# Gated edge-aggregating graph layer followed by masked graph attention

A Trainium2 kernel in raw Bass, and a series of changes to it. Each change is traced through the code, then its result is given.

Each node's neighbours are found eight at a time on the vector engine with `max` and `match_replace`; Pool gathers their rows of `T` into the 24 slots of `rows`, the vector engine multiplies them by the node features and builds one-hot rows in `hot`, and the tensor engine accumulates the products in `ps_agg`. After three rounds per tile (the A edges), nodes are sorted by degree and capped B rounds, then a runtime leftover loop, take the remaining edges. A GRU update, a layer norm, masked attention with a softmax, and a second layer norm follow on the tensor, scalar, vector and Pool engines. Every PSUM tensor fills one bank of 512 fp32 columns. Semaphore counts order the engines: for the A and B edges `edge_ready` counts vector writes and `hot_free` counts finished matmuls plus 4, and the small gate buffers carry an extra wait in most A rounds and in the leftover loop.

## The inputs

The reference program's inputs, by name, type and shape:

~~~text
x: float32 [512, 128]
adj: int32 [512, 512]
L0_gnn_edge_table: float32 [262144, 128]
L0_gnn_w_ih: float32 [384, 128]
L0_gnn_w_hh: float32 [384, 128]
L0_gnn_b_ih: float32 [384]
L0_gnn_b_hh: float32 [384]
L1_gnn_W: float32 [128, 128]
L1_gnn_a: float32 [256, 1]
~~~

## The kernel

This version passes the check below.

~~~python
from contextlib import ExitStack
import concourse.bass as bass
from concourse import mybir
F32 = mybir.dt.float32
BF16 = mybir.dt.bfloat16
I32 = mybir.dt.int32
U32 = mybir.dt.uint32
ALU = mybir.AluOpType
ACT = mybir.ActivationFunctionType
P = 128
TOP = 8
CAPS = (24, 12, 8, 4)
ROUNDS = 3
FIRST = ROUNDS * TOP
RING = FIRST
HOTS = 4
EPS = 1e-5
MASKED = -9e16
LEAST = -3e38
def resgnn_kernel(nc, x, xT, adj, adjT, T, w_ihT, w_hhT, b_ihT, b_hhT, W, WT, aT, out):
    N, H = x.shape
    TILES = N // P
    assert H == P and TILES == len(CAPS) and T.shape[0] == N * N
    B_ROUNDS = [(t, min(TOP, CAPS[t] - k), k == 0) for t in range(TILES) for k in range(0, CAPS[t], TOP)]
    NB = len(B_ROUNDS)
    B_FROM = [sum(n for _, n, _ in B_ROUNDS[:b]) for b in range(NB + 1)]
    B_LAST = [max(b for b in range(NB) if B_ROUNDS[b][0] == t) for t in range(TILES)]
    B_FIRST = [min(b for b in range(NB) if B_ROUNDS[b][0] == t) for t in range(TILES)]
    S_KEYS = [(n, n + 2) for n in (2 * t + B_FIRST[t] - t for t in range(TILES))]
    A_SLOTS = TILES * FIRST
    B_SLOTS = B_FROM[-1]
    with ExitStack() as ctx:
        def sb(name, shape, dt=F32):
            return ctx.enter_context(nc.sbuf_tensor(name, shape, dt))
        def sem(name):
            return ctx.enter_context(nc.semaphore(name))
        def bank(name):
            return ctx.enter_context(nc.psum_tensor(name, [P, 512], F32))
        ident = sb("ident", [P, P])
        ones = sb("ones", [P, P])
        zeros = sb("zeros", [P, 512], BF16)
        node_key = sb("node_key", [P, N])
        row_off = sb("row_off", [P, TILES])
        neg_half = sb("neg_half", [P, TILES])
        gate_in = sb("gate_in", [P, 1])
        gate_out = sb("gate_out", [P, 1])
        dve_gate = sb("dve_gate", [P, 2])
        x_j = sb("x_j", [P, TILES, H])
        adj_j = sb("adj_j", [P, TILES, N], I32)
        adj_i = sb("adj_i", [P, TILES, N], I32)
        x_t = sb("x_t", [P, N])
        w_ih = sb("w_ih", [P, 3 * H])
        w_hh = sb("w_hh", [P, 3 * H])
        b_ih = sb("b_ih", [P, 3])
        b_hh = sb("b_hh", [P, 3])
        w_att = sb("w_att", [P, H])
        w_att_t = sb("w_att_t", [P, H])
        a_att = sb("a_att", [P, 2])
        key = sb("key", [P, N])
        top = sb("top", [P, ROUNDS, TOP])
        idx = sb("idx", [P, ROUNDS, TOP], U32)
        rows = sb("rows", [P, RING, H])
        hot = sb("hot", [P, HOTS, N])
        deg = sb("deg", [P, TILES])
        order_key = sb("order_key", [P, TILES])
        diag = sb("diag", [P, TILES, P])
        rank = sb("rank", [P, TILES])
        rank_key = sb("rank_key", [P, TILES])
        counted = sb("counted", [P, TILES, N])
        perm = sb("perm", [P, TILES, N])
        facts = sb("facts", [P, TILES, 3])
        s_facts = sb("s_facts", [P, TILES, 3])
        s_idx = sb("s_idx", [P, TILES], U32)
        s_adj = sb("s_adj", [P, TILES, N], I32)
        s_x = sb("s_x", [P, TILES, H])
        s_key = sb("s_key", [P, TILES, N])
        s_top = sb("s_top", [P, NB, TOP])
        s_row = sb("s_row", [P, NB, TOP], U32)
        left_f = sb("left_f", [P, TILES])
        left = sb("left", [P, TILES], I32)
        c_top = sb("c_top", [P, TOP])
        c_idx = sb("c_idx", [P, TOP], U32)
        b_rz = sb("b_rz", [P, 2])
        b_hn = sb("b_hn", [P, 1])
        agg = sb("agg", [P, N])
        hn_half = sb("hn_half", [P, N])
        th_r = sb("th_r", [P, N])
        th_z = sb("th_z", [P, N])
        n_in = sb("n_in", [P, N])
        n_gate = sb("n_gate", [P, N])
        diff = sb("diff", [P, N])
        plus = sb("plus", [P, N])
        y_t = sb("y_t", [P, N])
        stats = sb("stats", [P, TILES, 6])
        moments = sb("moments", [P, TILES, 2])
        var_eps = sb("var_eps", [P, TILES])
        rstd = sb("rstd", [P, TILES])
        stats2 = sb("stats2", [P, TILES, 6])
        moments2 = sb("moments2", [P, TILES, 2])
        var_eps2 = sb("var_eps2", [P, TILES])
        rstd2 = sb("rstd2", [P, TILES])
        x1 = sb("x1", [P, TILES, H])
        x1_t = sb("x1_t", [P, N])
        att = sb("att", [P, 2])
        att2_all = sb("att2_all", [P, P])
        bound = sb("bound", [P, TILES, N])
        e_new = sb("e_new", [P, TILES, H])
        src = sb("src", [P, TILES])
        score = sb("score", [P, TILES, N])
        leaky = sb("leaky", [P, TILES, N])
        masked = sb("masked", [P, TILES, N])
        top_score = sb("top_score", [P, TILES])
        neg_top = sb("neg_top", [P, TILES])
        prob = sb("prob", [P, TILES, N])
        prob_sum = sb("prob_sum", [P, TILES])
        inv_sum = sb("inv_sum", [P, TILES])
        prob_t = sb("prob_t", [P, TILES, TILES, P])
        relu = sb("relu", [P, TILES, H])
        y2 = sb("y2", [P, TILES, H])
        out_sb = sb("out_sb", [P, TILES, H])
        ps_agg, ps_r, ps_z, ps_n, ps_h, ps_a, ps_b, ps_c = (
            bank(f"ps_{n}") for n in ("agg", "r", "z", "n", "h", "a", "b", "c"))
        PROB_BANKS = (ps_n, ps_h)
        OUT_BANKS = (ps_agg, ps_a, ps_b, ps_c)
        adj_in, x_in, adj_i_in, gru_in, att_in = (
            sem(n) for n in ("adj_in", "x_in", "adj_i_in", "gru_in", "att_in"))
        consts_ready = sem("consts_ready")
        ident_zero = sem("ident_zero")
        pool_gated = sem("pool_gated")
        dve_gated = sem("dve_gated")
        c_pool_gated = [sem(f"c_pool_gated{t}") for t in range(TILES)]
        c_dve_gated = [sem(f"c_dve_gated{t}") for t in range(TILES)]
        key_ready = sem("key_ready")
        top_ready = sem("top_ready")
        idx_ready = sem("idx_ready")
        gathered = [sem(f"gathered{s}") for s in range(RING)]
        edge_ready = sem("edge_ready")
        hot_free = sem("hot_free")
        deg_ready = sem("deg_ready")
        order_ready = sem("order_ready")
        diag_ready = sem("diag_ready")
        order_spread = sem("order_spread")
        rank_ready = sem("rank_ready")
        rank_key_ready = sem("rank_key_ready")
        facts_ready = sem("facts_ready")
        facts_sorted = sem("facts_sorted")
        s_facts_ready = sem("s_facts_ready")
        s_idx_ready = sem("s_idx_ready")
        left_f_ready = sem("left_f_ready")
        left_ready = sem("left_ready")
        s_in = sem("s_in")
        s_key_ready = sem("s_key_ready")
        s_top_ready = sem("s_top_ready")
        s_row_ready = sem("s_row_ready")
        c_key_ready = [sem(f"c_key_ready{t}") for t in range(TILES)]
        c_top_ready = [sem(f"c_top_ready{t}") for t in range(TILES)]
        c_idx_ready = [sem(f"c_idx_ready{t}") for t in range(TILES)]
        c_gathered = [sem(f"c_gathered{t}") for t in range(TILES)]
        c_edge_ready = [sem(f"c_edge_ready{t}") for t in range(TILES)]
        c_hot_free = [sem(f"c_hot_free{t}") for t in range(TILES)]
        bias_sum = sem("bias_sum")
        bias_ready = sem("bias_ready")
        hh_done = sem("hh_done")
        att_done = sem("att_done")
        att_ready = sem("att_ready")
        att_all_ready = sem("att_all_ready")
        hn_ready = sem("hn_ready")
        bound_ready = sem("bound_ready")
        agg_done = sem("agg_done")
        agg_copied = sem("agg_copied")
        gates_done = sem("gates_done")
        tanh_r = sem("tanh_r")
        tanh_z = sem("tanh_z")
        n_mul = sem("n_mul")
        n_sum = sem("n_sum")
        n_ready = sem("n_ready")
        mix = sem("mix")
        y_ready = sem("y_ready")
        y_turned = sem("y_turned")
        stats_ready = sem("stats_ready")
        moments_ready = sem("moments_ready")
        var_ready = sem("var_ready")
        rstd_ready = sem("rstd_ready")
        x1_ready = sem("x1_ready")
        x1_turned = sem("x1_turned")
        x1_t_ready = sem("x1_t_ready")
        src_done = sem("src_done")
        tgt_done = sem("tgt_done")
        e_done = sem("e_done")
        src_ready = sem("src_ready")
        e_ready = sem("e_ready")
        score_ready = sem("score_ready")
        leaky_ready = sem("leaky_ready")
        top_score_ready = sem("top_score_ready")
        neg_top_ready = sem("neg_top_ready")
        prob_ready = sem("prob_ready")
        prob_turned = sem("prob_turned")
        prob_t_ready = sem("prob_t_ready")
        inv_ready = sem("inv_ready")
        mixed = sem("mixed")
        relu_ready = sem("relu_ready")
        y2_ready = sem("y2_ready")
        stats2_ready = sem("stats2_ready")
        moments2_ready = sem("moments2_ready")
        var2_ready = sem("var2_ready")
        rstd2_ready = sem("rstd2_ready")
        out_ready = sem("out_ready")
        stored = sem("stored")
        block = ctx.enter_context(nc.Block())
        @block.sync
        def _(sp):
            sp.dma_start(adj_j[:, :, :], adjT.rearrange("(p c) i -> p c i", c=TILES)).then_inc(adj_in, 16)
            sp.dma_start(x_j[:, :, :], x.rearrange("(p c) h -> p c h", c=TILES)).then_inc(x_in, 16)
            for to, of in ((x_t, xT), (w_ih, w_ihT), (w_hh, w_hhT), (b_ih, b_ihT), (b_hh, b_hhT)):
                sp.dma_start(to[:, :], of).then_inc(gru_in, 16)
            for to, of in ((w_att, W), (w_att_t, WT), (a_att, aT)):
                sp.dma_start(to[:, :], of).then_inc(att_in, 16)
            sp.dma_start(adj_i[:, :, :], adj.rearrange("(c p) j -> p c j", p=P)).then_inc(adj_i_in, 16)
            out_v = out.rearrange("(c p) h -> c p h", p=P)
            for t in range(TILES):
                sp.wait_ge(out_ready, t + 1)
                sp.dma_start(out_v[t], out_sb[:, t, :]).then_inc(stored, 16)
            sp.wait_ge(stored, 16 * TILES)
        @block.gpsimd
        def _(pool):
            pool.iota(node_key[:, :], [[N, N]], base=N, channel_multiplier=0,
                      allow_small_or_imprecise_dtypes=True).then_inc(consts_ready, 1)
            pool.iota(row_off[:, :], [[1, TILES]], base=-N, channel_multiplier=TILES,
                      allow_small_or_imprecise_dtypes=True).then_inc(consts_ready, 1)
            pool.memset(ones[:, :], 1.0).then_inc(consts_ready, 1)
            pool.memset(zeros[:, :], 0.0).then_inc(consts_ready, 1)
            pool.memset(neg_half[:, :], -0.5).then_inc(consts_ready, 1)
            pool.memset(gate_in[:, :], 0.0).then_inc(consts_ready, 1)
            pool.memset(gate_out[:, :], 0.0).then_inc(pool_gated, 1)
            pool.memset(ident[:, :], 0.0).then_inc(ident_zero, 1)
            pool.wait_ge(ident_zero, 1)
            pool.affine_select(out=ident[:, :], in_=ident[:, :], compare_op=ALU.not_equal, fill=1.0, base=0,
                               pattern=[[-1, P]], channel_multiplier=1).then_inc(consts_ready, 1)
            def gate(passed, before):
                pool.wait_ge(passed, before)
                return pool.tensor_tensor(gate_out[:, :], gate_in[:, :], gate_in[:, :], ALU.mult)
            def gather(to, table, at):
                return pool.indirect_dma_start(to, None, table, bass.IndirectOffsetOnAxis(ap=at, axis=0))
            def gather_a(r):
                for k in range(TOP):
                    gather(rows[:, r * TOP + k, :], T, idx[:, r, k:k + 1]).then_inc(gathered[r * TOP + k], 16)
            pool.wait_ge(consts_ready, 7)
            with pool.Fori(0, TILES - 1) as c:
                for r in range(ROUNDS):
                    pool.wait_ge(idx_ready, c * ROUNDS + (r + 1))
                    gate(pool_gated, c * ROUNDS + (r + 1)).then_inc(pool_gated, 1)
                    gather_a(r)
            for r in range(ROUNDS):
                if r == ROUNDS - 1:
                    pool.wait_ge(s_idx_ready, 1)
                    for t in range(TILES):
                        gather(s_adj[:, t, :], adjT, s_idx[:, t:t + 1]).then_inc(s_in, 16)
                        gather(s_x[:, t, :], x, s_idx[:, t:t + 1]).then_inc(s_in, 16)
                pool.wait_ge(idx_ready, (TILES - 1) * ROUNDS + r + 1)
                gather_a(r)
            for b, (t, n, _) in enumerate(B_ROUNDS):
                pool.wait_ge(s_row_ready, b + 1)
                pool.wait_ge(hot_free, HOTS + A_SLOTS + B_FROM[b] + n - RING)
                for k in range(n):
                    s = (B_FROM[b] + k) % RING
                    gather(rows[:, s, :], T, s_row[:, b, k:k + 1]).then_inc(gathered[s], 16)
            pool.wait_ge(left_ready, 1)
            for t in range(TILES):
                n_left = pool.value_load(left[0:1, t:t + 1], min_val=0, max_val=N)
                with pool.If(n_left > 0):
                    pool.wait_ge(pool_gated, (TILES - 1) * ROUNDS + 1)
                    pool.memset(gate_out[:, :], 0.0).then_inc(c_pool_gated[t], TOP)
                    with pool.Fori(0, n_left, TOP) as i:
                        pool.wait_ge(c_idx_ready[t], i + TOP)
                        gate(c_pool_gated[t], i + TOP).then_inc(c_pool_gated[t], TOP)
                        for k in range(TOP):
                            gather(rows[:, k, :], T, c_idx[:, k:k + 1]).then_inc(c_gathered[t], 16)
            pool.wait_ge(var_ready, 1)
            pool.tensor_tensor(rstd[:, :], var_eps[:, :], neg_half[:, :], ALU.pow).then_inc(rstd_ready, 1)
            for t in range(TILES):
                pool.wait_ge(var2_ready, t + 1)
                pool.tensor_tensor(rstd2[:, t:t + 1], var_eps2[:, t:t + 1], neg_half[:, t:t + 1],
                                   ALU.pow).then_inc(rstd2_ready, 1)
        @block.vector
        def _(dve):
            def gate(passed, before):
                dve.wait_ge(passed, before)
                return dve.tensor_copy(dve_gate[:, 1:2], dve_gate[:, 0:1])
            def times_key(to, adjacency):
                return dve.scalar_tensor_tensor(out=to, in0=adjacency, scalar=0.0, in1=node_key[:, :],
                                                op0=ALU.not_equal, op1=ALU.mult)
            def row_index(to, of, offset):
                return dve.tensor_scalar(to, of, offset, 0.0, ALU.add, ALU.max)
            def build_key(c, first=False):
                if not first:
                    dve.wait_ge(key_ready, c * (ROUNDS + 1))
                times_key(key[:, :], adj_j[:, c, :]).then_inc(key_ready, 1)
            def find_a(c, r, done=None):
                if done is not None:
                    dve.wait_ge(edge_ready, done)
                dve.wait_ge(key_ready, c * (ROUNDS + 1) + (r + 1))
                gate(dve_gated, c * ROUNDS + (r + 1)).then_inc(dve_gated, 1)
                dve.max(top[:, r, :], key[:, :]).then_inc(top_ready, 1)
                dve.wait_ge(top_ready, c * ROUNDS + (r + 1))
                row_index(idx[:, r, :], top[:, r, :], row_off[:, bass.ds(c, 1)]).then_inc(idx_ready, 1)
                if r < ROUNDS - 1:
                    dve.match_replace(key[:, :], top[:, r, :], key[:, :], 0.0).then_inc(key_ready, 1)
                else:
                    dve.tensor_copy(facts[:, bass.ds(c, 1), 1:2].rearrange("p c f -> p (c f)"), top[:, r, TOP - 1:TOP]).then_inc(key_ready, 1)
            def edge(slot, hot_slot, free, arrived, key_of, adjacency, features):
                dve.wait_ge(hot_free, free)
                dve.scalar_tensor_tensor(out=hot[:, hot_slot, :], in0=node_key[:, :], scalar=key_of, in1=adjacency,
                                         op0=ALU.is_equal, op1=ALU.mult).then_inc(edge_ready, 1)
                dve.wait_ge(gathered[slot], arrived)
                dve.tensor_tensor(rows[:, slot, :], rows[:, slot, :], features, ALU.mult).then_inc(edge_ready, 1)
            def edges_a(c, r):
                for k in range(TOP):
                    slot = r * TOP + k
                    edge(slot, slot % HOTS, c * FIRST + (slot + 1), c * 16 + 16,
                         top[:, r, k:k + 1], adj_j[:, c, :], x_j[:, c, :])
            dve.memset(dve_gate[:, :], 0.0).then_inc(dve_gated, 1)
            dve.wait_ge(consts_ready, 7)
            dve.wait_ge(adj_in, 16)
            build_key(0, first=True)
            find_a(0, 0)
            find_a(0, 1)
            for c in range(TILES):
                dve.scalar_tensor_tensor(out=counted[:, c, :], in0=adj_j[:, c, :], scalar=0.0, in1=node_key[:, :],
                                         op0=ALU.not_equal, op1=ALU.min,
                                         accum_out=deg[:, c:c + 1]).then_inc(deg_ready, 1)
            dve.wait_ge(deg_ready, TILES)
            dve.scalar_tensor_tensor(out=order_key[:, :], in0=deg[:, :], scalar=float(N), in1=row_off[:, :],
                                     op0=ALU.mult, op1=ALU.add).then_inc(order_ready, 1)
            dve.tensor_copy(facts[:, :, 0], row_off[:, :]).then_inc(facts_ready, 1)
            dve.tensor_copy(facts[:, :, 2], deg[:, :]).then_inc(facts_ready, 1)
            dve.wait_ge(order_ready, 1)
            for c in range(TILES):
                dve.tensor_scalar(diag[:, c, :], ident[:, :], order_key[:, c:c + 1], None,
                                  ALU.mult).then_inc(diag_ready, 1)
            dve.wait_ge(order_spread, 1)
            for c in range(TILES):
                dve.tensor_scalar(counted[:, c, :], ps_a[:, :], order_key[:, c:c + 1], 0.0, ALU.is_gt, ALU.add,
                                  accum_out=rank[:, c:c + 1]).then_inc(rank_ready, 1)
            dve.wait_ge(rank_ready, TILES)
            dve.tensor_scalar(rank_key[:, :], rank[:, :], float(N), float(N), ALU.mult,
                              ALU.add).then_inc(rank_key_ready, 1)
            dve.wait_ge(rank_key_ready, 1)
            for c in range(TILES):
                dve.tensor_scalar(perm[:, c, :], node_key[:, :], rank_key[:, c:c + 1], None,
                                  ALU.is_equal).then_inc(facts_ready, 1)
            dve.wait_ge(x_in, 16)
            with dve.Fori(0, TILES - 1) as c:
                done = c * (2 * FIRST)
                edges_a(c, 0)
                find_a(c, 2, done + 2 * TOP)
                edges_a(c, 1)
                build_key(c + 1)
                find_a(c + 1, 0, done + 4 * TOP)
                edges_a(c, 2)
                find_a(c + 1, 1, done + 6 * TOP)
            def build_s_key(t):
                times_key(s_key[:, t, :], s_adj[:, t, :]).then_inc(s_key_ready, 1)
                dve.wait_ge(s_key_ready, S_KEYS[t][0] + 1)
                dve.scalar_tensor_tensor(out=s_key[:, t, :], in0=s_key[:, t, :], scalar=s_facts[:, t, 1:2],
                                         in1=s_key[:, t, :], op0=ALU.is_lt, op1=ALU.mult).then_inc(s_key_ready, 1)
            def find_b(b):
                t, n, first = B_ROUNDS[b]
                if first:
                    build_s_key(t)
                dve.wait_ge(s_key_ready, S_KEYS[t][1] + (b - B_FIRST[t]))
                dve.max(s_top[:, b, :], s_key[:, t, :]).then_inc(s_top_ready, 1)
                dve.wait_ge(s_top_ready, b + 1)
                row_index(s_row[:, b, :], s_top[:, b, :], s_facts[:, t, 0:1]).then_inc(s_row_ready, 1)
                if b != B_LAST[t]:
                    dve.match_replace(s_key[:, t, :], s_top[:, b, :], s_key[:, t, :], 0.0).then_inc(s_key_ready, 1)
            def edges_b(b):
                t, n, _ = B_ROUNDS[b]
                for k in range(n):
                    g = A_SLOTS + B_FROM[b] + k
                    edge(g % RING, g % HOTS, g + 1, 16 * (g // RING + 1),
                         s_top[:, b, k:k + 1], s_adj[:, t, :], s_x[:, t, :])
            last = TILES - 1
            edges_a(last, 0)
            find_a(last, 2, last * (2 * FIRST) + 2 * TOP)
            dve.wait_ge(facts_sorted, 1)
            dve.tensor_copy(s_facts[:, :, :], ps_b[:, 0:TILES * 3].rearrange("p (t f) -> p t f", f=3)).then_inc(
                s_facts_ready, 1)
            dve.wait_ge(s_facts_ready, 1)
            dve.tensor_scalar(s_idx[:, :], s_facts[:, :, 0], float(N), None, ALU.add).then_inc(s_idx_ready, 1)
            for t in range(TILES):
                dve.tensor_scalar(left_f[:, t:t + 1], s_facts[:, t, 2:3], -float(FIRST + CAPS[t]), 0.0, ALU.add,
                                  ALU.max).then_inc(left_f_ready, 1)
            dve.wait_ge(left_f_ready, TILES)
            dve.tensor_copy(left[:, :], left_f[:, :]).then_inc(left_ready, 1)
            edges_a(last, 1)
            dve.wait_ge(s_in, 32 * TILES)
            find_b(0)
            find_b(1)
            edges_a(last, 2)
            for b in range(NB):
                if b + 2 < NB:
                    find_b(b + 2)
                edges_b(b)
            dve.wait_ge(left_ready, 1)
            for t in range(TILES):
                n_left = dve.value_load(left[0:1, t:t + 1], min_val=0, max_val=N)
                with dve.If(n_left > 0):
                    dve.wait_ge(dve_gated, TILES * ROUNDS + 1)
                    dve.memset(dve_gate[:, :], 0.0).then_inc(c_dve_gated[t], TOP)
                    final = s_top[:, B_LAST[t], B_ROUNDS[B_LAST[t]][1] - 1:B_ROUNDS[B_LAST[t]][1]]
                    times_key(s_key[:, t, :], s_adj[:, t, :]).then_inc(c_key_ready[t], 1)
                    dve.wait_ge(c_key_ready[t], 1)
                    dve.scalar_tensor_tensor(out=s_key[:, t, :], in0=s_key[:, t, :], scalar=final,
                                             in1=s_key[:, t, :], op0=ALU.is_lt,
                                             op1=ALU.mult).then_inc(c_key_ready[t], TOP - 1)
                    dve.wait_ge(hot_free, A_SLOTS + B_SLOTS + HOTS)
                    with dve.Fori(0, n_left, TOP) as i:
                        dve.wait_ge(c_key_ready[t], i + TOP)
                        gate(c_dve_gated[t], i + TOP).then_inc(c_dve_gated[t], TOP)
                        dve.max(c_top[:, :], s_key[:, t, :]).then_inc(c_top_ready[t], TOP)
                        dve.wait_ge(c_top_ready[t], i + TOP)
                        row_index(c_idx[:, :], c_top[:, :], s_facts[:, t, 0:1]).then_inc(c_idx_ready[t], TOP)
                        dve.match_replace(s_key[:, t, :], c_top[:, :], s_key[:, t, :], 0.0).then_inc(
                            c_key_ready[t], TOP)
                        dve.wait_ge(c_gathered[t], i * 16 + 16 * TOP)
                        for k in range(TOP):
                            if k >= HOTS:
                                dve.wait_ge(c_hot_free[t], i + (k - HOTS + 1))
                            dve.scalar_tensor_tensor(out=hot[:, k % HOTS, :], in0=node_key[:, :],
                                                     scalar=c_top[:, k:k + 1], in1=s_adj[:, t, :],
                                                     op0=ALU.is_equal, op1=ALU.mult).then_inc(c_edge_ready[t], 1)
                            dve.tensor_tensor(rows[:, k, :], rows[:, k, :], s_x[:, t, :],
                                              ALU.mult).then_inc(c_edge_ready[t], 1)
                        dve.wait_ge(c_hot_free[t], i + TOP)
            dve.wait_ge(tanh_r, 1)
            dve.wait_ge(hn_ready, 1)
            dve.scalar_tensor_tensor(out=n_in[:, :], in0=th_r[:, :], scalar=1.0, in1=hn_half[:, :],
                                     op0=ALU.add, op1=ALU.mult).then_inc(n_mul, 1)
            dve.wait_ge(n_mul, 1)
            dve.wait_ge(gates_done, 3)
            dve.tensor_tensor(n_in[:, :], n_in[:, :], ps_n[:, :], ALU.add).then_inc(n_sum, 1)
            dve.wait_ge(n_ready, 1)
            dve.tensor_tensor(diff[:, :], x_t[:, :], n_gate[:, :], ALU.subtract).then_inc(mix, 1)
            dve.tensor_tensor(plus[:, :], x_t[:, :], n_gate[:, :], ALU.add).then_inc(mix, 1)
            dve.wait_ge(tanh_z, 1)
            dve.wait_ge(mix, 1)
            dve.scalar_tensor_tensor(out=diff[:, :], in0=th_z[:, :], scalar=1.0, in1=diff[:, :],
                                     op0=ALU.add, op1=ALU.mult).then_inc(mix, 1)
            dve.wait_ge(mix, 3)
            dve.scalar_tensor_tensor(out=y_t[:, :], in0=diff[:, :], scalar=0.5, in1=plus[:, :],
                                     op0=ALU.mult, op1=ALU.add).then_inc(y_ready, 1)
            dve.wait_ge(y_turned, TILES)
            for t in range(TILES):
                dve.bn_stats(stats[:, t, :], ps_a[:, t * P:(t + 1) * P]).then_inc(stats_ready, 1)
            for t in range(TILES):
                dve.wait_ge(stats_ready, t + 1)
                dve.bn_aggr(moments[:, t, :], stats[:, t, :]).then_inc(moments_ready, 1)
            dve.wait_ge(moments_ready, TILES)
            dve.tensor_scalar(var_eps[:, :], moments[:, :, 1], EPS, None, ALU.add).then_inc(var_ready, 1)
            dve.wait_ge(rstd_ready, 1)
            for t in range(TILES):
                dve.tensor_scalar(x1[:, t, :], ps_a[:, t * P:(t + 1) * P], moments[:, t, 0:1], rstd[:, t:t + 1],
                                  ALU.subtract, ALU.mult).then_inc(x1_ready, 1)
            for t in range(TILES):
                dve.wait_ge(score_ready, t + 1)
                dve.scalar_tensor_tensor(out=leaky[:, t, :], in0=score[:, t, :], scalar=0.01, in1=score[:, t, :],
                                         op0=ALU.mult, op1=ALU.max).then_inc(leaky_ready, 1)
                dve.wait_ge(leaky_ready, t + 1)
                dve.tensor_tensor_reduce(out=masked[:, t, :], in0=leaky[:, t, :], in1=bound[:, t, :], scale=1.0,
                                         scalar=LEAST, op0=ALU.add, op1=ALU.max,
                                         accum_out=top_score[:, t:t + 1]).then_inc(top_score_ready, 1)
                dve.wait_ge(top_score_ready, t + 1)
                dve.tensor_scalar(neg_top[:, t:t + 1], top_score[:, t:t + 1], -1.0, None,
                                  ALU.mult).then_inc(neg_top_ready, 1)
            def finish(t):
                dve.wait_ge(relu_ready, t + 1)
                dve.tensor_tensor(y2[:, t, :], relu[:, t, :], x1[:, t, :], ALU.add).then_inc(y2_ready, 1)
                dve.wait_ge(y2_ready, t + 1)
                dve.bn_stats(stats2[:, t, :], y2[:, t, :]).then_inc(stats2_ready, 1)
                dve.wait_ge(stats2_ready, t + 1)
                dve.bn_aggr(moments2[:, t, :], stats2[:, t, :]).then_inc(moments2_ready, 1)
                dve.wait_ge(moments2_ready, t + 1)
                dve.tensor_scalar(var_eps2[:, t:t + 1], moments2[:, t, 1:2], EPS, None, ALU.add).then_inc(
                    var2_ready, 1)
                dve.wait_ge(rstd2_ready, t + 1)
                dve.tensor_scalar(out_sb[:, t, :], y2[:, t, :], moments2[:, t, 0:1], rstd2[:, t:t + 1],
                                  ALU.subtract, ALU.mult).then_inc(out_ready, 1)
            for t in range(TILES + 1):
                if t < TILES:
                    dve.wait_ge(prob_turned, t + 1)
                    dve.tensor_copy(prob_t[:, t, :, :].rearrange("p c i -> p (c i)"),
                                    PROB_BANKS[t % 2][:, :]).then_inc(prob_t_ready, 1)
                    dve.wait_ge(prob_ready, t + 1)
                    dve.reciprocal(inv_sum[:, t:t + 1], prob_sum[:, t:t + 1]).then_inc(inv_ready, 1)
                if t >= 1:
                    finish(t - 1)
        @block.scalar
        def _(act):
            act.wait_ge(gru_in, 16 * 5)
            for g in range(2):
                act.activation(b_rz[:, g:g + 1], b_ih[:, g:g + 1], ACT.Identity,
                               bias=b_hh[:, g:g + 1]).then_inc(bias_sum, 1)
            act.wait_ge(bias_sum, 2)
            act.mul(b_rz[:, :], b_rz[:, :], 0.5).then_inc(bias_ready, 1)
            act.mul(b_hn[:, :], b_hh[:, 2:3], 0.5).then_inc(bias_ready, 1)
            act.wait_ge(hh_done, 1)
            act.wait_ge(bias_ready, 2)
            act.activation(hn_half[:, :], ps_h[:, :], ACT.Identity, bias=b_hn[:, 0:1], scale=0.5).then_inc(hn_ready, 1)
            act.wait_ge(att_done, 1)
            act.copy(att[:, :], ps_c[:, 0:2]).then_inc(att_ready, 1)
            act.wait_ge(consts_ready, 7)
            act.wait_ge(att_ready, 1)
            act.mul(att2_all[:, :], ones[:, :], att[:, 1:2]).then_inc(att_all_ready, 1)
            act.wait_ge(adj_i_in, 16)
            for t in range(TILES):
                act.activation(bound[:, t, :], adj_i[:, t, :], ACT.Relu).then_inc(bound_ready, 1)
                act.wait_ge(bound_ready, 3 * t + 1)
                act.activation(bound[:, t, :], bound[:, t, :], ACT.Sign).then_inc(bound_ready, 1)
                act.wait_ge(bound_ready, 3 * t + 2)
                act.activation(bound[:, t, :], bound[:, t, :], ACT.Copy, scale=-MASKED,
                               bias=MASKED).then_inc(bound_ready, 1)
            act.wait_ge(agg_done, 1)
            act.copy(agg[:, :], ps_agg[:, :]).then_inc(agg_copied, 1)
            act.wait_ge(gates_done, 1)
            act.activation(th_r[:, :], ps_r[:, :], ACT.Tanh, bias=b_rz[:, 0:1], scale=0.5).then_inc(tanh_r, 1)
            act.wait_ge(gates_done, 2)
            act.activation(th_z[:, :], ps_z[:, :], ACT.Tanh, bias=b_rz[:, 1:2], scale=0.5).then_inc(tanh_z, 1)
            act.wait_ge(n_sum, 1)
            act.activation(n_gate[:, :], n_in[:, :], ACT.Tanh, bias=b_ih[:, 2:3]).then_inc(n_ready, 1)
            act.wait_ge(x1_turned, TILES)
            act.copy(x1_t[:, :], ps_b[:, :]).then_inc(x1_t_ready, 1)
            act.wait_ge(src_done, 1)
            act.copy(src[:, :], ps_c[:, 0:TILES]).then_inc(src_ready, 1)
            act.wait_ge(src_ready, 1)
            act.wait_ge(tgt_done, 1)
            for t in range(TILES):
                act.activation(score[:, t, :], ps_z[:, :], ACT.Identity, bias=src[:, t:t + 1]).then_inc(score_ready, 1)
            act.wait_ge(e_done, 1)
            act.copy(e_new[:, :, :].rearrange("p t h -> p (t h)"), ps_r[:, :]).then_inc(e_ready, 1)
            for t in range(TILES):
                act.wait_ge(neg_top_ready, t + 1)
                act.activation(prob[:, t, :], masked[:, t, :], ACT.Exp, bias=neg_top[:, t:t + 1],
                               accum_out=prob_sum[:, t:t + 1]).then_inc(prob_ready, 1)
            for t in range(TILES):
                act.wait_ge(mixed, t + 1)
                act.wait_ge(inv_ready, t + 1)
                act.activation(relu[:, t, :], OUT_BANKS[t][:, 0:H], ACT.Relu,
                               scale=inv_sum[:, t:t + 1]).then_inc(relu_ready, 1)
        @block.tensor
        def _(pe):
            pe.wait_ge(consts_ready, 7)
            pe.matmul(ps_agg[:, :], zeros[:, 0:P], zeros[:, :], start=True, stop=False,
                      skip_group_check=True).then_inc(hot_free, HOTS)
            pe.wait_ge(gru_in, 16 * 5)
            pe.matmul(ps_h[:, :], w_hh[:, 2 * H:3 * H], x_t[:, :], start=True, stop=True).then_inc(hh_done, 1)
            pe.wait_ge(att_in, 16 * 3)
            pe.matmul(ps_c[:, 0:2], w_att[:, :], a_att[:, :], start=True, stop=True).then_inc(att_done, 1)
            for c in range(TILES):
                pe.wait_ge(diag_ready, c + 1)
                spread = pe.matmul(ps_a[:, c * P:(c + 1) * P], ones[:, :], diag[:, c, :], start=True, stop=True)
            spread.then_inc(order_spread, 1)
            for g, bank_of in enumerate((ps_r, ps_z)):
                pe.matmul(bank_of[:, :], w_hh[:, g * H:(g + 1) * H], x_t[:, :], start=True, stop=False,
                          skip_group_check=True)
            def add_edge(slot, hot_slot, ready):
                pe.wait_ge(edge_ready, ready)
                pe.matmul(ps_agg[:, :], rows[:, slot, :], hot[:, hot_slot, :], start=False, stop=False,
                          skip_group_check=True).then_inc(hot_free, 1)
            with pe.Fori(0, TILES - 1) as c:
                for s in range(FIRST):
                    add_edge(s, s % HOTS, c * (2 * FIRST) + (2 * s + 2))
            for s in range(FIRST):
                g = (TILES - 1) * FIRST + s
                if s == TOP:
                    pe.wait_ge(facts_ready, 2 + TILES)
                    pe.wait_ge(key_ready, TILES * (ROUNDS + 1))
                    for t in range(TILES):
                        for c in range(TILES):
                            turned = pe.matmul(ps_b[:, 3 * t:3 * t + 3], perm[:, c, t * P:(t + 1) * P],
                                               facts[:, c, :], start=(c == 0), stop=(c == TILES - 1))
                    turned.then_inc(facts_sorted, 1)
                add_edge(s, g % HOTS, 2 * g + 2)
            for n in range(B_SLOTS):
                g = A_SLOTS + n
                add_edge(g % RING, g % HOTS, 2 * g + 2)
            pe.wait_ge(left_ready, 1)
            for t in range(TILES):
                n_left = pe.value_load(left[0:1, t:t + 1], min_val=0, max_val=N)
                with pe.If(n_left > 0):
                    with pe.Fori(0, n_left, TOP) as i:
                        for k in range(TOP):
                            pe.wait_ge(c_edge_ready[t], i * 2 + (2 * k + 2))
                            pe.matmul(ps_agg[:, :], rows[:, k, :], hot[:, k % HOTS, :], start=False, stop=False,
                                      skip_group_check=True).then_inc(c_hot_free[t], 1)
            pe.matmul(ps_agg[:, :], zeros[:, 0:P], zeros[:, :], start=False, stop=True,
                      skip_group_check=True).then_inc(agg_done, 1)
            pe.wait_ge(agg_copied, 1)
            for g, bank_of in enumerate((ps_r, ps_z)):
                pe.matmul(bank_of[:, :], w_ih[:, g * H:(g + 1) * H], agg[:, :], start=False, stop=True,
                          skip_group_check=True).then_inc(gates_done, 1)
            pe.matmul(ps_n[:, :], w_ih[:, 2 * H:3 * H], agg[:, :], start=True, stop=True).then_inc(gates_done, 1)
            pe.wait_ge(y_ready, 1)
            for t in range(TILES):
                pe.transpose(ps_a[:, t * P:(t + 1) * P], y_t[:, t * P:(t + 1) * P], ident[:, :]).then_inc(y_turned, 1)
            for t in range(TILES):
                pe.wait_ge(x1_ready, t + 1)
                pe.transpose(ps_b[:, t * P:(t + 1) * P], x1[:, t, :], ident[:, :]).then_inc(x1_turned, 1)
            pe.wait_ge(x1_t_ready, 1)
            for t in range(TILES):
                source = pe.matmul(ps_c[:, t:t + 1], x1_t[:, t * P:(t + 1) * P], att[:, 0:1], start=True, stop=True)
            source.then_inc(src_done, 1)
            pe.wait_ge(att_all_ready, 1)
            pe.matmul(ps_z[:, :], att2_all[:, :], x1_t[:, :], start=True, stop=True).then_inc(tgt_done, 1)
            for t in range(TILES):
                made = pe.matmul(ps_r[:, t * P:(t + 1) * P], x1_t[:, t * P:(t + 1) * P], w_att_t[:, :],
                                 start=True, stop=True)
            made.then_inc(e_done, 1)
            def mix_values(t):
                pe.wait_ge(prob_t_ready, t + 1)
                for c in range(TILES):
                    made = pe.matmul(OUT_BANKS[t][:, 0:H], prob_t[:, t, c, :], e_new[:, c, :],
                                     start=(c == 0), stop=(c == TILES - 1))
                made.then_inc(mixed, 1)
            pe.wait_ge(e_ready, 1)
            for t in range(TILES):
                pe.wait_ge(prob_ready, t + 1)
                if t >= 2:
                    pe.wait_ge(prob_t_ready, t - 1)
                for c in range(TILES):
                    turned = pe.transpose(PROB_BANKS[t % 2][:, c * P:(c + 1) * P], prob[:, t, c * P:(c + 1) * P],
                                          ident[:, :])
                turned.then_inc(prob_turned, 1)
                if t >= 1:
                    mix_values(t - 1)
            mix_values(TILES - 1)
def kernel(x, adj, L0_gnn_edge_table, L0_gnn_w_ih, L0_gnn_w_hh, L0_gnn_b_ih, L0_gnn_b_hh, L1_gnn_W, L1_gnn_a):
    import numpy as np
    import concourse.bacc as bacc
    from concourse.bass_utils import run_bass_kernel_spmd
    x, adj = np.asarray(x), np.asarray(adj)
    w, a = np.asarray(L1_gnn_W), np.asarray(L1_gnn_a)
    H = x.shape[1]
    laid = {
        "x": x,
        "xT": x.T,
        "adj": adj,
        "adjT": adj.T,
        "T": np.asarray(L0_gnn_edge_table),
        "w_ihT": np.asarray(L0_gnn_w_ih).T,
        "w_hhT": np.asarray(L0_gnn_w_hh).T,
        "b_ihT": np.asarray(L0_gnn_b_ih).reshape(3, H).T,
        "b_hhT": np.asarray(L0_gnn_b_hh).reshape(3, H).T,
        "W": w,
        "WT": w.T,
        "aT": a.reshape(2, H).T,
    }
    nc = bacc.Bacc("TRN2", target_bir_lowering=False, num_devices=1)
    arrays, args = {}, {}
    for name, value in laid.items():
        value = np.ascontiguousarray(value)
        arrays[f"in_{name}"] = value
        args[name] = nc.dram_tensor(f"in_{name}", value.shape, mybir.dt.from_np(value.dtype),
                                    kind="ExternalInput").ap()
    args["out"] = nc.dram_tensor("out_x", x.shape, F32, kind="ExternalOutput").ap()
    resgnn_kernel(nc, **args)
    return run_bass_kernel_spmd(nc, [arrays], core_ids=[0]).results[0]["out_x"]
~~~

## The check

Each version is built for the chip and then run in the instruction-level simulator with its race detector on. The run must end, and the outputs must be finite and agree with the reference within bounds. A version can fail by a data race (a PSUM bank conflict among them), a semaphore race, a deadlock, NaN or inf, wrong values, a read of memory that it has not written, or a refusal by the build. The simulator fills memory that was never written with NaN and refuses most reads of bytes that still belong to an earlier tile.

## Change 1, to the kernel above

This one passes the check and is taken as given; a later change starts from it.

~~~diff
--- before.py
+++ after.py
@@ -231,7 +231,7 @@
             pool.memset(zeros[:, :], 0.0).then_inc(consts_ready, 1)
             pool.memset(neg_half[:, :], -0.5).then_inc(consts_ready, 1)
             pool.memset(gate_in[:, :], 0.0).then_inc(consts_ready, 1)
-            pool.memset(gate_out[:, :], 0.0).then_inc(pool_gated, 1)
+            pool.memset(gate_out[:, 0:1], 0.0).then_inc(pool_gated, 1)
             pool.memset(ident[:, :], 0.0).then_inc(ident_zero, 1)
             pool.wait_ge(ident_zero, 1)
             pool.affine_select(out=ident[:, :], in_=ident[:, :], compare_op=ALU.not_equal, fill=1.0, base=0,
~~~

## Change 2, on top of change 1

~~~diff
--- before.py
+++ after.py
@@ -43,8 +43,8 @@
         row_off = sb("row_off", [P, TILES])
         neg_half = sb("neg_half", [P, TILES])
         gate_in = sb("gate_in", [P, 1])
-        gate_out = sb("gate_out", [P, 1])
-        dve_gate = sb("dve_gate", [P, 2])
+        gate_out = sb("gate_out", [P, 1 + TILES])
+        dve_gate = sb("dve_gate", [P, 2 + TILES])
         x_j = sb("x_j", [P, TILES, H])
         adj_j = sb("adj_j", [P, TILES, N], I32)
         adj_i = sb("adj_i", [P, TILES, N], I32)
@@ -236,9 +236,9 @@
             pool.wait_ge(ident_zero, 1)
             pool.affine_select(out=ident[:, :], in_=ident[:, :], compare_op=ALU.not_equal, fill=1.0, base=0,
                                pattern=[[-1, P]], channel_multiplier=1).then_inc(consts_ready, 1)
-            def gate(passed, before):
+            def gate(passed, before, place=0):
                 pool.wait_ge(passed, before)
-                return pool.tensor_tensor(gate_out[:, :], gate_in[:, :], gate_in[:, :], ALU.mult)
+                return pool.tensor_tensor(gate_out[:, place:place + 1], gate_in[:, :], gate_in[:, :], ALU.mult)
             def gather(to, table, at):
                 return pool.indirect_dma_start(to, None, table, bass.IndirectOffsetOnAxis(ap=at, axis=0))
             def gather_a(r):
@@ -268,11 +268,10 @@
             for t in range(TILES):
                 n_left = pool.value_load(left[0:1, t:t + 1], min_val=0, max_val=N)
                 with pool.If(n_left > 0):
-                    pool.wait_ge(pool_gated, (TILES - 1) * ROUNDS + 1)
-                    pool.memset(gate_out[:, :], 0.0).then_inc(c_pool_gated[t], TOP)
+                    pool.memset(gate_out[:, 1 + t:2 + t], 0.0).then_inc(c_pool_gated[t], TOP)
                     with pool.Fori(0, n_left, TOP) as i:
                         pool.wait_ge(c_idx_ready[t], i + TOP)
-                        gate(c_pool_gated[t], i + TOP).then_inc(c_pool_gated[t], TOP)
+                        gate(c_pool_gated[t], i + TOP, 1 + t).then_inc(c_pool_gated[t], TOP)
                         for k in range(TOP):
                             gather(rows[:, k, :], T, c_idx[:, k:k + 1]).then_inc(c_gathered[t], 16)
             pool.wait_ge(var_ready, 1)
@@ -283,9 +282,9 @@
                                    ALU.pow).then_inc(rstd2_ready, 1)
         @block.vector
         def _(dve):
-            def gate(passed, before):
+            def gate(passed, before, place=0):
                 dve.wait_ge(passed, before)
-                return dve.tensor_copy(dve_gate[:, 1:2], dve_gate[:, 0:1])
+                return dve.tensor_copy(dve_gate[:, 1 + place:2 + place], dve_gate[:, 0:1])
             def times_key(to, adjacency):
                 return dve.scalar_tensor_tensor(out=to, in0=adjacency, scalar=0.0, in1=node_key[:, :],
                                                 op0=ALU.not_equal, op1=ALU.mult)
@@ -318,7 +317,7 @@
                     slot = r * TOP + k
                     edge(slot, slot % HOTS, c * FIRST + (slot + 1), c * 16 + 16,
                          top[:, r, k:k + 1], adj_j[:, c, :], x_j[:, c, :])
-            dve.memset(dve_gate[:, :], 0.0).then_inc(dve_gated, 1)
+            dve.memset(dve_gate[:, 0:2], 0.0).then_inc(dve_gated, 1)
             dve.wait_ge(consts_ready, 7)
             dve.wait_ge(adj_in, 16)
             build_key(0, first=True)
@@ -405,8 +404,7 @@
             for t in range(TILES):
                 n_left = dve.value_load(left[0:1, t:t + 1], min_val=0, max_val=N)
                 with dve.If(n_left > 0):
-                    dve.wait_ge(dve_gated, TILES * ROUNDS + 1)
-                    dve.memset(dve_gate[:, :], 0.0).then_inc(c_dve_gated[t], TOP)
+                    dve.memset(dve_gate[:, 2 + t:3 + t], 0.0).then_inc(c_dve_gated[t], TOP)
                     final = s_top[:, B_LAST[t], B_ROUNDS[B_LAST[t]][1] - 1:B_ROUNDS[B_LAST[t]][1]]
                     times_key(s_key[:, t, :], s_adj[:, t, :]).then_inc(c_key_ready[t], 1)
                     dve.wait_ge(c_key_ready[t], 1)
~~~

Both gate buffers gain a column per tile, the leftover sections clear only that column without their former waits, and only Pool's `gate` call passes a `place`. Two things are to be checked: whether each leftover write of `dve_gate[:, 1:2]` is ordered after the earlier `gate` writes there, and whether each write of `gate_out[:, 1 + t:2 + t]` is ordered after that column's `memset`.

The leftover `gate(c_dve_gated[t], i + TOP)` takes `place=0`, so it writes `dve_gate[:, 1:2]`, as every `gate` in `find_a` does. The last of those stands in `find_a(last, 2)`. After it the vector engine runs `dve.max`, awaits its `top_ready` count, and then does all the B-round work. The awaited count is raised by `dve.max`, which comes after that `gate`, so the wait covers the `gate` write too. Inside a leftover loop each `gate` adds 8 and the next waits for 8 more. Between two tiles the wait on the last `dve.max`, which comes after the last `gate`, covers that `gate` write. The writes are ordered.

`gate_out` has 5 columns. In the version it starts from the opening `memset` names column 0, and the A-round `gate` calls write column 0. Column `1 + t` therefore belongs to tile `t` alone, and its `memset` has no earlier access to follow. It raises `c_pool_gated[t]` to 8; the `gate` at `i` = 0 waits for 8, at `i` = 8 for 16. Each write follows the one before it.

Verdict: it passes the check.

Result: the version passed the check.

## Change 3, to the kernel above

~~~diff
--- before.py
+++ after.py
@@ -121,7 +121,6 @@
         ps_agg, ps_r, ps_z, ps_n, ps_h, ps_a, ps_b, ps_c = (
             bank(f"ps_{n}") for n in ("agg", "r", "z", "n", "h", "a", "b", "c"))
         PROB_BANKS = (ps_n, ps_h)
-        OUT_BANKS = (ps_agg, ps_a, ps_b, ps_c)
         adj_in, x_in, adj_i_in, gru_in, att_in = (
             sem(n) for n in ("adj_in", "x_in", "adj_i_in", "gru_in", "att_in"))
         consts_ready = sem("consts_ready")
@@ -260,7 +259,7 @@
                 gather_a(r)
             for b, (t, n, _) in enumerate(B_ROUNDS):
                 pool.wait_ge(s_row_ready, b + 1)
-                pool.wait_ge(hot_free, HOTS + A_SLOTS + B_FROM[b] + n - RING)
+                pool.wait_ge(edge_ready, 2 * (A_SLOTS + B_FROM[b] + n - RING))
                 for k in range(n):
                     s = (B_FROM[b] + k) % RING
                     gather(rows[:, s, :], T, s_row[:, b, k:k + 1]).then_inc(gathered[s], 16)
@@ -449,8 +448,8 @@
             dve.wait_ge(mix, 3)
             dve.scalar_tensor_tensor(out=y_t[:, :], in0=diff[:, :], scalar=0.5, in1=plus[:, :],
                                      op0=ALU.mult, op1=ALU.add).then_inc(y_ready, 1)
-            dve.wait_ge(y_turned, TILES)
-            for t in range(TILES):
+            for t in range(TILES):
+                dve.wait_ge(y_turned, t + 1)
                 dve.bn_stats(stats[:, t, :], ps_a[:, t * P:(t + 1) * P]).then_inc(stats_ready, 1)
             for t in range(TILES):
                 dve.wait_ge(stats_ready, t + 1)
@@ -527,8 +526,9 @@
             act.activation(th_z[:, :], ps_z[:, :], ACT.Tanh, bias=b_rz[:, 1:2], scale=0.5).then_inc(tanh_z, 1)
             act.wait_ge(n_sum, 1)
             act.activation(n_gate[:, :], n_in[:, :], ACT.Tanh, bias=b_ih[:, 2:3]).then_inc(n_ready, 1)
-            act.wait_ge(x1_turned, TILES)
-            act.copy(x1_t[:, :], ps_b[:, :]).then_inc(x1_t_ready, 1)
+            for t in range(TILES):
+                act.wait_ge(x1_turned, t + 1)
+                act.copy(x1_t[:, t * P:(t + 1) * P], ps_b[:, t * P:(t + 1) * P]).then_inc(x1_t_ready, 1)
             act.wait_ge(src_done, 1)
             act.copy(src[:, :], ps_c[:, 0:TILES]).then_inc(src_ready, 1)
             act.wait_ge(src_ready, 1)
@@ -544,7 +544,7 @@
             for t in range(TILES):
                 act.wait_ge(mixed, t + 1)
                 act.wait_ge(inv_ready, t + 1)
-                act.activation(relu[:, t, :], OUT_BANKS[t][:, 0:H], ACT.Relu,
+                act.activation(relu[:, t, :], ps_agg[:, t * P:(t + 1) * P], ACT.Relu,
                                scale=inv_sum[:, t:t + 1]).then_inc(relu_ready, 1)
         @block.tensor
         def _(pe):
@@ -605,7 +605,7 @@
             for t in range(TILES):
                 pe.wait_ge(x1_ready, t + 1)
                 pe.transpose(ps_b[:, t * P:(t + 1) * P], x1[:, t, :], ident[:, :]).then_inc(x1_turned, 1)
-            pe.wait_ge(x1_t_ready, 1)
+            pe.wait_ge(x1_t_ready, TILES)
             for t in range(TILES):
                 source = pe.matmul(ps_c[:, t:t + 1], x1_t[:, t * P:(t + 1) * P], att[:, 0:1], start=True, stop=True)
             source.then_inc(src_done, 1)
@@ -618,7 +618,7 @@
             def mix_values(t):
                 pe.wait_ge(prob_t_ready, t + 1)
                 for c in range(TILES):
-                    made = pe.matmul(OUT_BANKS[t][:, 0:H], prob_t[:, t, c, :], e_new[:, c, :],
+                    made = pe.matmul(ps_agg[:, t * P:(t + 1) * P], prob_t[:, t, c, :], e_new[:, c, :],
                                      start=(c == 0), stop=(c == TILES - 1))
                 made.then_inc(mixed, 1)
             pe.wait_ge(e_ready, 1)
~~~

Pool's B-round wait moves from `hot_free` to `edge_ready`, `ps_a` and `ps_b` are read tile by tile, and `ps_agg` replaces `OUT_BANKS`. Two things are to be checked: whether each `rows` slot has been read by its matmul before `gather` overwrites it, and whether reads of one quarter of `ps_a`, `ps_b` or `ps_agg` are safe while the tensor engine writes another.

`rows` has 24 slots. For `b` = 1 Pool waits for `edge_ready` of 2 * (96 + 8 + 8 - 24) = 176 and fills slots 8 to 15, which hold A edges 80 to 87. Their matmuls raise `hot_free`, while `edge_ready` counts only vector writes. Count 176 means the vector engine has finished edge 87. Before that edge it waited for `hot_free` of 88, which is 4 plus 84 matmuls, so edges 0 to 83 are known to be read. `s_row_ready` adds nothing, since `find_b(1)` stands before `edges_a(last, 2)`. Round 0 and slots 8 to 11 are covered. Slot 12 holds edge 84: the gather with `k` = 4 can overwrite it while its matmul still reads it.

Each of `ps_a`, `ps_b` and `ps_agg` is one bank of 512 fp32 columns on the same 128 partitions. `y_turned` of 1 lets the vector engine read `ps_a` while three transposes still write that bank, and two engines in one bank and quadrant collide even at different columns. This second fault comes later, because `y_ready` depends on `agg_done`, which follows every edge matmul.

Verdict: it fails with a data race.

Result: the version failed with a data race.

~~~text
RaceCondition: Single-core race (core 0)
WRITE(rows) without proper synchronization with prior op READ(rows) which is PE instruction #110, but this WRITE is only synchronized with PE instructions through #109. The current op is SDMA packets on SWDGE queue 0 (qPoolDynamic) engines 0,1,2,3,4,5,6,7,8,9,10,11,12,13,14,15 (#116 on engine 0).
Prior Instruction I-1936 :  PE Matmult wait:S[edge_ready]>=170 out=[dt.float32@ps_agg_set:[[512, 128], [1, 512]]] in=[dt.float32@hot_set:[[2048, 128], [1, 512]], dt.float32@rows_set+1536:[[3072, 128], [1, 128]]] start_tensor_calc=False stop_tensor_calc=False tile_size=(128, 128) tile_position=(0, 0)  update:S[hot_free]++1
[cut]
~~~

## Change 4, on top of change 2

~~~diff
--- before.py
+++ after.py
@@ -317,7 +317,7 @@
                     slot = r * TOP + k
                     edge(slot, slot % HOTS, c * FIRST + (slot + 1), c * 16 + 16,
                          top[:, r, k:k + 1], adj_j[:, c, :], x_j[:, c, :])
-            dve.memset(dve_gate[:, 0:2], 0.0).then_inc(dve_gated, 1)
+            dve.memset(dve_gate[:, :], 0.0).then_inc(dve_gated, 1)
             dve.wait_ge(consts_ready, 7)
             dve.wait_ge(adj_in, 16)
             build_key(0, first=True)
@@ -414,7 +414,7 @@
                     dve.wait_ge(hot_free, A_SLOTS + B_SLOTS + HOTS)
                     with dve.Fori(0, n_left, TOP) as i:
                         dve.wait_ge(c_key_ready[t], i + TOP)
-                        gate(c_dve_gated[t], i + TOP).then_inc(c_dve_gated[t], TOP)
+                        gate(c_dve_gated[t], i + TOP, 1 + t).then_inc(c_dve_gated[t], TOP)
                         dve.max(c_top[:, :], s_key[:, t, :]).then_inc(c_top_ready[t], TOP)
                         dve.wait_ge(c_top_ready[t], i + TOP)
                         row_index(c_idx[:, :], c_top[:, :], s_facts[:, t, 0:1]).then_inc(c_idx_ready[t], TOP)
~~~

The opening `memset` covers all of `dve_gate`, and the leftover loop's vector `gate` writes the tile's own column. Two things are to be checked: whether the opening `memset` is known complete before the leftover `memset` rewrites `dve_gate[:, 2 + t:3 + t]`, and whether `c_dve_gated[t]` orders every `gate` write of that column after the write before it.

The opening `memset` is the first instruction to raise `dve_gated`, by 1. The first `find_a(0, 0)` calls `gate(dve_gated, c * ROUNDS + (r + 1))`, which waits for 1, and nothing else can have supplied that count. The vector engine therefore knows all 6 columns are cleared before its first `gate`, long before the leftover section. The 12 `gate` calls of `find_a` use `place=0`: they read column 0 and write column 1. Between the opening `memset` and the leftover one, no line touches column `2 + t`, so the rewrite needs no further wait.

With `place` equal to `1 + t`, the leftover `gate` writes `dve_gate[:, 1 + place:2 + place]`, which is column `2 + t`. The leftover `memset` of that column raises `c_dve_gated[t]` by 8. The `gate` at `i` = 0 waits for 8, which only that `memset` can give. It adds 8 itself, so the `gate` at `i` = 8 waits for 16, the one at `i` = 16 for 24. Other tiles have their own column and semaphore. Every write follows its predecessor's completion.

Verdict: it passes the check.

Result: the version passed the check.

## Change 5, on top of change 2

~~~diff
--- before.py
+++ after.py
@@ -231,7 +231,7 @@
             pool.memset(zeros[:, :], 0.0).then_inc(consts_ready, 1)
             pool.memset(neg_half[:, :], -0.5).then_inc(consts_ready, 1)
             pool.memset(gate_in[:, :], 0.0).then_inc(consts_ready, 1)
-            pool.memset(gate_out[:, 0:1], 0.0).then_inc(pool_gated, 1)
+            pool.memset(gate_out[:, :], 0.0).then_inc(pool_gated, 1)
             pool.memset(ident[:, :], 0.0).then_inc(ident_zero, 1)
             pool.wait_ge(ident_zero, 1)
             pool.affine_select(out=ident[:, :], in_=ident[:, :], compare_op=ALU.not_equal, fill=1.0, base=0,
@@ -414,7 +414,7 @@
                     dve.wait_ge(hot_free, A_SLOTS + B_SLOTS + HOTS)
                     with dve.Fori(0, n_left, TOP) as i:
                         dve.wait_ge(c_key_ready[t], i + TOP)
-                        gate(c_dve_gated[t], i + TOP).then_inc(c_dve_gated[t], TOP)
+                        gate(c_dve_gated[t], i + TOP, 1 + t).then_inc(c_dve_gated[t], TOP)
                         dve.max(c_top[:, :], s_key[:, t, :]).then_inc(c_top_ready[t], TOP)
                         dve.wait_ge(c_top_ready[t], i + TOP)
                         row_index(c_idx[:, :], c_top[:, :], s_facts[:, t, 0:1]).then_inc(c_idx_ready[t], TOP)
~~~

The opening Pool `memset` covers all of `gate_out`, and the leftover loop's vector `gate` writes the tile's own column. Two things are to be checked: whether the opening `memset` is known complete before the leftover `memset` rewrites `gate_out[:, 1 + t:2 + t]`, and whether `c_dve_gated[t]` orders every `gate` write of `dve_gate[:, 2 + t:3 + t]` after the write before it.

The opening Pool `memset` of `gate_out` now writes 5 columns and raises `pool_gated` to 1. The first `gate` of the A loop, at `c` = 0 and `r` = 0, waits for `pool_gated` of 1, a count only that `memset` can have given. All Pool work after this point follows the finished `memset`. The 9 A-round `gate` calls write column 0, so column `1 + t` is untouched until the leftover `memset` rewrites it. That `memset` raises `c_pool_gated[t]` to 8, and the `gate` at `i` = 0 waits for 8.

On the vector engine `place` equal to `1 + t` selects `dve_gate[:, 2 + t:3 + t]`. The opening `memset` there covers columns 0 and 1, and `find_a` writes column 1, so tile `t` alone owns this column. Its `memset` brings `c_dve_gated[t]` to 8. The `gate` at `i` = 0 waits for 8 and adds 8, the `gate` at `i` = 8 waits for 16, and the count grows with `i` by the same step. Each write waits for the completion of the one before it.

Verdict: it passes the check.

Result: the version passed the check.

## Change 6, on top of change 2

~~~diff
--- before.py
+++ after.py
@@ -268,10 +268,11 @@
             for t in range(TILES):
                 n_left = pool.value_load(left[0:1, t:t + 1], min_val=0, max_val=N)
                 with pool.If(n_left > 0):
-                    pool.memset(gate_out[:, 1 + t:2 + t], 0.0).then_inc(c_pool_gated[t], TOP)
+                    pool.wait_ge(pool_gated, (TILES - 1) * ROUNDS + 1)
+                    pool.memset(gate_out[:, :], 0.0).then_inc(c_pool_gated[t], TOP)
                     with pool.Fori(0, n_left, TOP) as i:
                         pool.wait_ge(c_idx_ready[t], i + TOP)
-                        gate(c_pool_gated[t], i + TOP, 1 + t).then_inc(c_pool_gated[t], TOP)
+                        gate(c_pool_gated[t], i + TOP).then_inc(c_pool_gated[t], TOP)
                         for k in range(TOP):
                             gather(rows[:, k, :], T, c_idx[:, k:k + 1]).then_inc(c_gathered[t], 16)
             pool.wait_ge(var_ready, 1)
@@ -414,7 +415,7 @@
                     dve.wait_ge(hot_free, A_SLOTS + B_SLOTS + HOTS)
                     with dve.Fori(0, n_left, TOP) as i:
                         dve.wait_ge(c_key_ready[t], i + TOP)
-                        gate(c_dve_gated[t], i + TOP).then_inc(c_dve_gated[t], TOP)
+                        gate(c_dve_gated[t], i + TOP, 1 + t).then_inc(c_dve_gated[t], TOP)
                         dve.max(c_top[:, :], s_key[:, t, :]).then_inc(c_top_ready[t], TOP)
                         dve.wait_ge(c_top_ready[t], i + TOP)
                         row_index(c_idx[:, :], c_top[:, :], s_facts[:, t, 0:1]).then_inc(c_idx_ready[t], TOP)
~~~

Pool's leftover section again waits on `pool_gated`, clears all of `gate_out` and gates on column 0, while the vector `gate` there writes the tile's own column. Two things are to be checked: whether each whole `memset` of `gate_out` is ordered after all earlier writes of it, and whether `c_dve_gated[t]` orders each `gate` write of `dve_gate[:, 2 + t:3 + t]` after that column's `memset`.

The opening `memset` gives `pool_gated` 1 and the A loop's `gate` calls, 3 trips of 3 rounds, give 9 more; the last tile's `gather_a` calls have no `gate`. The restored wait for (4 - 1) * 3 + 1 = 10 thus covers every earlier write outside the leftover section. A later tile's `memset` comes after the previous tile's `gate` writes in program order, but no wait covers the last of them. The Trainium skill, "GPSIMD Engine Reference", states that core k serves partitions 16k to 16k+15 of every instruction and starts the next one once its share is finished. Both instructions name all 128 partitions, so each core overwrites only what it wrote itself; that is no wait, but the kernel above has the same pair and passes the check. The new `gate` on column 0 then waits for `c_pool_gated[t]` of 8.

The vector `gate` with `place` of `1 + t` writes column `2 + t`. The opening `memset` covers columns 0 and 1, so only tile `t` writes this column. Its `memset` raises `c_dve_gated[t]` to 8, the `gate` at `i` = 0 waits for 8, and each trip adds 8 to both the count and the wait. The `memset` is complete before any `gate` writes there.

Verdict: it passes the check.

Result: the version passed the check.

## Change 7, on top of change 2

~~~diff
--- before.py
+++ after.py
@@ -404,7 +404,8 @@
             for t in range(TILES):
                 n_left = dve.value_load(left[0:1, t:t + 1], min_val=0, max_val=N)
                 with dve.If(n_left > 0):
-                    dve.memset(dve_gate[:, 2 + t:3 + t], 0.0).then_inc(c_dve_gated[t], TOP)
+                    dve.wait_ge(dve_gated, TILES * ROUNDS + 1)
+                    dve.memset(dve_gate[:, :], 0.0).then_inc(c_dve_gated[t], TOP)
                     final = s_top[:, B_LAST[t], B_ROUNDS[B_LAST[t]][1] - 1:B_ROUNDS[B_LAST[t]][1]]
                     times_key(s_key[:, t, :], s_adj[:, t, :]).then_inc(c_key_ready[t], 1)
                     dve.wait_ge(c_key_ready[t], 1)
@@ -414,7 +415,7 @@
                     dve.wait_ge(hot_free, A_SLOTS + B_SLOTS + HOTS)
                     with dve.Fori(0, n_left, TOP) as i:
                         dve.wait_ge(c_key_ready[t], i + TOP)
-                        gate(c_dve_gated[t], i + TOP).then_inc(c_dve_gated[t], TOP)
+                        gate(c_dve_gated[t], i + TOP, 1 + t).then_inc(c_dve_gated[t], TOP)
                         dve.max(c_top[:, :], s_key[:, t, :]).then_inc(c_top_ready[t], TOP)
                         dve.wait_ge(c_top_ready[t], i + TOP)
                         row_index(c_idx[:, :], c_top[:, :], s_facts[:, t, 0:1]).then_inc(c_idx_ready[t], TOP)
~~~

The vector leftover section again waits on `dve_gated` and clears all of `dve_gate`, and its `gate` writes the tile's own column. Two things are to be checked: whether each whole `memset` of `dve_gate` is ordered after every earlier `gate` access, including a previous tile's, and whether `c_dve_gated[t]` orders each `gate` write of `dve_gate[:, 2 + t:3 + t]` after the write before it.

The opening `memset` raises `dve_gated` to 1, and `find_a` runs 12 times, each with one `gate` that adds 1. The restored wait for `TILES * ROUNDS + 1` is 13, so every access of columns 0 and 1 from the A rounds is complete before the leftover `memset` clears all 6 columns. A previous tile's last `gate` reads column 0 and writes that tile's column. After it come `dve.max` with an awaited `c_top_ready[t]`, `row_index`, `match_replace` and 16 edge operations. The vector queue is strict FIFO, so the awaited `dve.max` finishes after this `gate`, which is therefore finished before the next whole `memset`.

The `gate` in tile `t` writes `dve_gate[:, 2 + t:3 + t]` and reads column 0, both cleared by the `memset` that raises `c_dve_gated[t]` to 8. At `i` = 0 it waits for 8, so the clear is complete. It adds 8, and the trip at `i` = 8 waits for 16. Within the tile no second write of the column starts before the first is counted.

Verdict: it passes the check.

Result: the version passed the check.
